# A change to a kernel

A Trainium2 kernel in Tile for eight cores. Each change is traced through the code before it is run; then its result is given, and at the end why.

## The inputs

From the reference program:

~~~python
kernel_name = 'mk_seq_preln_d1_jaxref_r4_17151c'
_drawn_inputs = setup_float32
def setup_float32(seed: int=0):
    np.random.seed(seed)
    _w = jnp.asarray
    def _L0_attn_setup():
        import jax, jax.numpy as jnp
        import numpy as np
        DIM_MODEL = 512
        DQK = 64
        DV = 64
        NUM_HEADS = 32
        NUM_GROUPS = 8
        H_PER_G = NUM_HEADS // NUM_GROUPS
        ROPE_THETA = 10000.0
        RMS_EPS = 1e-06
        def _rope(x):
            d = x.shape[-1]
            s = x.shape[-2]
            inv_freq = 1.0 / ROPE_THETA ** (jnp.arange(0, d, 2, dtype=jnp.float32) / d)
            ang = jnp.arange(s, dtype=jnp.float32)[:, None] * inv_freq[None, :]
            cos, sin = (jnp.cos(ang), jnp.sin(ang))
            x1, x2 = (x[..., :d // 2], x[..., d // 2:])
            return jnp.concatenate([x1 * cos - x2 * sin, x2 * cos + x1 * sin], axis=-1)
        key = jax.random.key(0)
        k1, k2, k3 = jax.random.split(key, 3)
        b, s = (2, 512)
        concat = NUM_HEADS * DQK + NUM_GROUPS * (DQK + DV)
        x = jax.random.normal(k1, (b, s, DIM_MODEL), dtype=jnp.float32)
        w_in = jax.random.normal(k2, (concat, DIM_MODEL), dtype=jnp.float32) * DIM_MODEL ** (-0.5)
        w_out = jax.random.normal(k3, (DIM_MODEL, NUM_HEADS * DV), dtype=jnp.float32) * (NUM_HEADS * DV) ** (-0.5)
        rms_w = jnp.ones((DIM_MODEL,), dtype=jnp.float32)
        return {'x': x, 'w_in': w_in, 'w_out': w_out, 'rms_w': rms_w}
    _L0_attn_in = _L0_attn_setup()
    def _L0_ffn_setup():
        import jax, jax.numpy as jnp
        import numpy as np
        D_MODEL = 512
        D_EXPERT = 2048
        EPS = 1e-08
        def ternary_quant(w):
            scale = jnp.mean(jnp.abs(w)) + EPS
            q = jnp.clip(jnp.round(w / scale), -1.0, 1.0) * scale
            return w + jax.lax.stop_gradient(q - w)
        key = jax.random.key(0)
        k_x, k_up, k_gate, k_down = jax.random.split(key, 4)
        std_in = 1.0 / np.sqrt(D_MODEL)
        std_exp = 1.0 / np.sqrt(D_EXPERT)
        return {'x': jax.random.normal(k_x, (4, 512, D_MODEL), dtype=jnp.float32), 'W_up': jax.random.normal(k_up, (D_EXPERT, D_MODEL), dtype=jnp.float32) * std_in, 'W_gate': jax.random.normal(k_gate, (D_EXPERT, D_MODEL), dtype=jnp.float32) * std_in, 'W_down': jax.random.normal(k_down, (D_MODEL, D_EXPERT), dtype=jnp.float32) * std_exp}
    _L0_ffn_in = _L0_ffn_setup()
    _d = {'L0_attn_x': _L0_attn_in['x'], 'L0_attn_w_in': _L0_attn_in['w_in'], 'L0_attn_w_out': _L0_attn_in['w_out'], 'L0_attn_rms_w': _L0_attn_in['rms_w'], 'L0_ffn_W_up': _L0_ffn_in['W_up'], 'L0_ffn_W_gate': _L0_ffn_in['W_gate'], 'L0_ffn_W_down': _L0_ffn_in['W_down']}
    _x0 = _d['L0_attn_x']
    _d['L0_attn_x'] = jax.random.normal(jax.random.fold_in(jax.random.key(0), 1), (1, 2048, 512), dtype=_x0.dtype)
    del _x0
    return _d
def setup_float32(seed=0):
    import zlib
    import numpy as np
    out = dict(_drawn_inputs(seed))
    spreads = {'L0_attn_rms_w': (1.0, 0.6)}
    factors = {}
    for name, (base, spread) in spreads.items():
        noise = np.random.default_rng([zlib.crc32(name.encode()), seed]).standard_normal(out[name].shape)
        drawn = base * np.exp(spread * noise) if base else spread * noise
        out[name] = jnp.asarray(drawn.astype(out[name].dtype))
    for name, factor in factors.items():
        out[name] = (out[name] * factor).astype(out[name].dtype)
    return out
def setup_inputs():
    return {k: jnp.asarray(v).astype(jnp.bfloat16) for k, v in setup_float32(0).items()}
~~~

## The kernel

This version passes the check below. Parts that the changes do not touch are left out, as marked.

~~~python
import numpy as np
from concourse import mybir
import concourse.bass as bass
from concourse.kernels.custom_comms.mesh import tile_mesh_allgather_device, tile_mesh_alltoall_device
F = mybir.ActivationFunctionType
A = mybir.AluOpType
BF = mybir.dt.bfloat16
F32 = mybir.dt.float32
I32 = mybir.dt.int32
X = mybir.AxisListType.X
G = [list(range(8))]
CORES = ("core_a", "core_b", "hbm")
# ... lines 13 to 19 left out
def _tables():
# ... lines 21 to 27 left out
    rope = np.stack([cos, sin], axis=1).astype(np.float32)
# ... lines 29 to 39 left out
    tri = (q >= k).astype(np.float32)
    misc = np.concatenate([eye, pq, pk, tri], axis=1)
    return rope, misc
def kernel(tc, ins, outs):
    nc = tc.nc
    x = ins["L0_attn_x"][0]
    w_in, w_out, rms = ins["L0_attn_w_in"], ins["L0_attn_w_out"], ins["L0_attn_rms_w"]
    W_up, W_gate, W_down = ins["L0_ffn_W_up"], ins["L0_ffn_W_gate"], ins["L0_ffn_W_down"]
    out = outs[0][0]
    rope_np, misc_np = _tables()
# ... lines 50 to 72 stand in the diff
            out=wi[:, 0:2, :],
            in_=w_in[bass.ds(pid * 256, 256), :].rearrange("(a p) d -> p a d", p=128),
        )
        rope = sb.tile([128, 4, 2, 512], BF, name="rope")
        wu = sb.tile([128, 2, 512], BF, name="wu")
        wg = sb.tile([128, 2, 512], BF, name="wg")
        wd = sb.tile([128, 4, 256], BF, name="wd")
        wo = sb.tile([128, 4, 256], BF, name="wo")
        ones = sb.tile([128, 128], F32, name="ones")
        nc.gpsimd.memset(ones[:], 1.0)
# ... lines 83 to 200 stand in the diff
                u = dict(c=c, hd=hd)
                gs = [[(4 * c, 0, 0), (4 * c + 1, 1, 0), (4 * c + 3, 3, 384)], [(4 * c + 2, 2, 0)]]
                gs += [[(j, 0, 0), (j + 1, 0, 0)] for j in range(0, 4 * c, 2)]
                for i, g in enumerate(gs):
                    groups.append(dict(u=u, g=g, gi=i, first=i == 0, last=i == len(gs) - 1))
                units.append(u)
        osbs = {}
        def row_max(u, ntri, eyef):
            c, hd = u["c"], u["hd"]
            m, hi = hd // 2, hd % 2
            qq = (qS, qT) if hi else (qT, qS)
            nm = wk.tile([128, 4], F32, tag="nm")
            for i in range(4):
                qb = 4 * c + i
                parts = []
                for par in range(2):
                    r = slice(64 * par, 64 * par + 64)
                    pairs = (qb - par) // 2 + 1
                    parts += [(par, r, a, min(a + 4, pairs)) for a in range(0, pairs, 4)]
                pm = wk.tile([128, 4], F32, tag="pm")
                for s_, (par, r, a, b) in enumerate(parts):
                    ps = pM.tile([128, 4, 128], F32, tag="mm")
                    diag = qb % 2 == par and b == qb // 2 + 1
                    nc.tensor.matmul(
                        ps[:, 0 : b - a, :],
                        lhsT=qq[par][r, m, 128 * qb : 128 * qb + 128],
                        rhs=k2[r, a:b, :],
# ... lines 228 to 231 left out
                    if diag:
                        nc.tensor.matmul(
                            ps[:, b - a - 1, :], lhsT=ntri, rhs=ident, start=False, stop=True, skip_group_check=True
                        )
                    nc.vector.tensor_reduce(
                        pm[:, s_ : s_ + 1], ps[:, 0 : b - a, :].rearrange("p a b -> p (a b)"), axis=X, op=A.max
                    )
                nc.vector.tensor_reduce(nm[:, i : i + 1], pm[:, 0 : len(parts)], axis=X, op=A.max)
            nc.vector.tensor_scalar(nm[:], nm[:], -1.0, None, A.mult)
            pt = pM.tile([4, 128], F32, tag="mm")
            nc.tensor.transpose(pt[:], nm[:], eyef)
            nmT = wk.tile([4, 128], F32, tag="nmT")
            nc.vector.tensor_copy(nmT[:], pt[:])
            return nmT
        def scores(G_, exact=None):
            u, c = G_["u"], G_["u"]["c"]
            m, hi = u["hd"] // 2, u["hd"] % 2
            qq = (qS, qT) if hi else (qT, qS)
            S = pS.tile([128, 2, 512], F32, tag="S")
            for j, q0, col in G_["g"]:
                par = j % 2
                r = slice(64 * par, 64 * par + 64)
                nc.tensor.matmul(
                    S[:, par, col : col + 512 - 128 * q0],
                    lhsT=k2[r, j // 2, :],
                    rhs=qq[par][r, m, 512 * c + 128 * q0 : 512 * c + 512],
                    start=(col == 0),
                    stop=exact is None,
                    skip_group_check=True,
                )
                if exact is None:
                    continue
                nmT, ntri, eyef = exact
                for q_ in range(q0, 4):
                    cc = col + 128 * (q_ - q0)
                    o = S[:, par, cc : cc + 128]
                    if j == 4 * c + q_:
                        nc.tensor.matmul(o, lhsT=ident, rhs=ntri, start=False, stop=False, skip_group_check=True)
                    nc.tensor.matmul(
                        o,
                        lhsT=eyef[0:4, q_ : q_ + 1].to_broadcast([4, 128]),
                        rhs=nmT[:],
                        start=False,
                        stop=True,
                        skip_group_check=True,
                    )
            P = wk.tile([128, 2, 512], BF, tag="P", bufs=5)
            G_["P"] = P
            if G_["gi"] == 1:
                nc.scalar.activation(P[:, 0, 0:256], S[:, 0, 0:256], F.Exp, scale=0.125)
                if exact is None:
                    nc.vector.tensor_tensor(P[:, 0, 0:128], P[:, 0, 0:128], tri, op=A.mult)
            else:
                nc.scalar.activation(P[:], S[:], F.Exp, scale=0.125)
                if G_["gi"] == 0 and exact is None:
                    nc.vector.tensor_tensor(
                        P[:, :, 0:128], P[:, :, 0:128], tri.unsqueeze(1).to_broadcast([128, 2, 128]), op=A.mult
                    )
                    nc.vector.tensor_tensor(P[:, 1, 384:512], P[:, 1, 384:512], tri, op=A.mult)
        def values(G_):
            u, P = G_["u"], G_["P"]
            c, hd = u["c"], u["hd"]
            if G_["first"]:
                O0 = pO.tile([128, 4, 65], F32, tag="O0")
                O1 = pO.tile([128, 4, 65], F32, tag="O1")
                u["O"] = (O0, O1)
            O = u["O"]
            for j, q0, col in G_["g"]:
                for q_ in range(q0, 4):
                    cc = col + 128 * (q_ - q0)
                    for r in range(2):
                        rr = slice(64 * r, 64 * r + 64)
                        nc.tensor.matmul(
                            O[r][:, q_, :],
                            lhsT=P[rr, j % 2, cc : cc + 128],
                            rhs=vaug[rr, j, :],
                            start=(G_["first"] and j == 4 * c and q_ == 0),
                            stop=(G_["last"] and j == G_["g"][-1][0]),
                            skip_group_check=True,
                        )
            if not G_["last"]:
                return
            if hd == 0:
# ... lines 315 to 328 stand in the diff
                op=A.mult,
# ... lines 330 to 341 stand in the diff
        ab1 = sb.tile([128, 3], F32, name="ab1")
# ... lines 343 to 349 stand in the diff
        def scales():
            for i, w in enumerate((wu, wg, wd)):
# ... lines 352 to 357 stand in the diff
            nc.vector.tensor_scalar(sc[:], ps[:], 1.0 / (2048 * 512), 1e-8, A.mult, A.add)
            nc.vector.tensor_scalar(thr[:, 0, :], sc[:], 0.5, None, A.mult)
            nc.vector.tensor_scalar(thr[:, 1, :], sc[:], -0.5, None, A.mult)
            nc.vector.tensor_scalar(scl[:, 0:1], sc[:, 0:1], -0.5, None, A.mult)
            nc.vector.tensor_tensor(scl[:, 1:2], sc[:, 1:2], sc[:, 2:3], op=A.mult)
            nc.vector.tensor_tensor(scl[:, 1:2], scl[:, 1:2], scl[:, 0:1], op=A.mult)
        def prep_wo():
            woTo = wk.tile([128, 2, 512], BF, tag="wTo")
            for a in range(2):
# ... lines 367 to 411 stand in the diff
                    lhsT=oR[T][i // 8][:, i % 8, :],
                    rhs=woT[:, i % 8, i // 8, :],
# ... lines 414 to 542 stand in the diff
        cnt1 = wk.tile([128, 1], F32, tag="cnt1", bufs=1)
        flag = wk.tile([128, 1], I32, tag="flag", bufs=1)
        dflat = den[:].rearrange("p a b c -> p (a b c)")
        nc.vector.tensor_scalar(safe[:], dflat, 1e26, None, A.is_lt)
        nc.vector.scalar_tensor_tensor(safe[:], dflat, 1e-22, safe[:], A.is_gt, A.mult)
        nc.vector.tensor_reduce(cnt[:], safe[:], axis=X, op=A.add)
        tile_mesh_allgather_device(tc, cntR[:], cnt[:], "R p k -> S p R k", replica_groups=G, stream="f")
        nc.vector.tensor_reduce(cnt1[:], cntR[:].rearrange("p r k -> p (r k)"), axis=X, op=A.add)
        pf = pM.tile([128, 1], F32, tag="mm")
        nc.tensor.matmul(pf[:], lhsT=ones[:], rhs=cnt1[:], start=True, stop=True)
        nc.vector.tensor_scalar(flag[:], pf[:], 65535.5, None, A.is_lt)
        unsafe = nc.values_load(flag[0:1, 0:1], min_val=0, max_val=1)
        with tc.If(unsafe > 0):
            ntri_t = wk.tile([128, 128], BF, tag="ntri", bufs=1)
            nc.vector.tensor_scalar(ntri_t[:], tri, -1.0, 1e30, A.add, A.mult)
            eyef = wk.tile([128, 128], F32, tag="eyef", bufs=1)
            nc.vector.tensor_copy(eyef[:], ident)
            for G_ in groups:
                u = G_["u"]
                if G_["first"]:
                    u["max"] = row_max(u, ntri_t[:], eyef[:])
                scores(G_, (u["max"], ntri_t[:], eyef[:]))
# ... lines 565 to 568 stand in the diff
~~~

## The check

Each version is built for the chip and then run in the instruction-level simulator with its race detector on. The run must end, and the outputs must be finite and agree with the reference within bounds. A version can fail by a data race, a semaphore race, a deadlock, NaN or inf, wrong values, a read of memory that it has not written, or a refusal by the build. The simulator fills memory that was never written with NaN and refuses most reads of bytes that still belong to an earlier tile. Tile gives a tile its slot at its first write; tiles of one tag take their slots in the order in which the code first writes them, while other ready work may be reordered; a deadlock over slots is found when the kernel is built. The race detector takes semaphore waits and drains, with what follows from them, as order. Queue order serves between TensorE's matmuls and transposes, except in the row-tile case below; on another engine it does not order a compute instruction's write after an earlier compute instruction's read, whatever the distance. It also counts as data races, when nothing orders them, two engines on one PSUM bank and 32-partition quadrant, reads included; two matmuls from different row tiles of one tiling mode into one bank and quadrant; and two Pool instructions in which different Q7 cores both read or both write the same 16 partitions, the cores being counted from each operand's start partition. A wait on an engine's compute instruction covers its earlier compute instructions. Most reads of SBUF or PSUM bytes last written under another tensor's name are refused, padding included.

## Change 1, to the kernel above

~~~diff
--- before.py
+++ after.py
@@ -50,23 +50,31 @@
     import ml_dtypes
     rope_d = nc.inline_tensor(rope_np.astype(ml_dtypes.bfloat16), name="rope_tab")
     misc_d = nc.inline_tensor(misc_np.astype(ml_dtypes.bfloat16), name="misc_tab")
-    pid = nc.sync.partition_id()
-    pid_a = nc.scalar.partition_id()
     sb = tc.sbuf_pool(name="sb", bufs=1)
     wk = tc.sbuf_pool(name="wk", bufs=2)
     with sb as sb, wk as wk, tc.psum_pool(name="pS", bufs=2) as pS, tc.psum_pool(
         name="pO", bufs=1
     ) as pO, tc.psum_pool(name="pM", bufs=2) as pM:
+        woT = sb.tile([128, 8, 2, 512], BF, name="woT")
+        x0, y0 = woT[:, 0:4, 0, :], woT[:, 0:4, 1, :]
+        for i in range(4):
+            eng = nc.scalar if i % 2 else nc.sync
+            eng.dma_start(out=x0[:, i, :], in_=x[128 * i : 128 * i + 128, :])
         misc = sb.tile([128, 4, 128], BF, name="misc")
         nc.scalar.dma_start(out=misc[:], in_=misc_d[:, :].rearrange("p (a b) -> p a b", a=4))
         ident, permq, permk, tri = (misc[:, i, :] for i in range(4))
+        pid = nc.sync.partition_id()
+        pid_a = nc.scalar.partition_id()
         xt = sb.tile([128, 2, 512], BF, name="xt")
-        nc.sync.dma_start(out=xt[:, 0, :], in_=x[bass.ds(pid * 128, 128), :])
-        nc.scalar.dma_start(out=xt[:, 1, :], in_=x[bass.ds(pid_a * 128 + 1024, 128), :])
         wi = sb.tile([128, 3, 512], BF, name="wi")
+        rw = sb.tile([128, 4], BF, name="rw")
+        for c in range(4):
+            eng, p_ = (nc.scalar, pid_a) if c % 2 else (nc.sync, pid)
+            eng.dma_start(
+                out=xt[64 * (c % 2) : 64 * (c % 2) + 64, c // 2, :], in_=x[bass.ds(p_ * 64 + 512 * c, 64), :]
+            )
         nc.sync.dma_start(out=wi[0:64, 2, :], in_=w_in[bass.ds(pid * 64 + 2048, 64), :])
         nc.scalar.dma_start(out=wi[64:128, 2, :], in_=w_in[bass.ds(pid_a * 64 + 2560, 64), :])
-        rw = sb.tile([128, 4], BF, name="rw")
         with nc.allow_non_contiguous_dma(reason="512 values"):
             nc.scalar.dma_start(out=rw[:], in_=rms[:].rearrange("(k p) -> p k", p=128))
         nc.sync.dma_start(
@@ -83,118 +91,163 @@
         k2 = sb.tile([128, 8, 128], BF, name="k2")
         vaug = sb.tile([128, 16, 65], BF, name="vaug")
         nc.gpsimd.memset(vaug[:], 1.0)
-        st = sb.tile([128, 2, 6], F32, name="st")
-        mv = sb.tile([128, 2, 2], F32, name="mv")
-        vv = sb.tile([128, 2, 2], F32, name="vv")
-        rs = sb.tile([128, 2, 2], F32, name="rs")
-        y = sb.tile([128, 2, 512], BF, name="y")
+        st = sb.tile([128, 6, 6], F32, name="st")
+        mv = sb.tile([128, 6, 2], F32, name="mv")
+        vv = sb.tile([128, 8], F32, name="vv")
+        rs = sb.tile([128, 8], F32, name="rs")
+        nb = sb.tile([128, 4], F32, name="nb")
+        rwf = sb.tile([128, 4], F32, name="rwf")
         xres = sb.tile([128, 2, 512], F32, name="xres")
-        yTo = [sb.tile([128, 4, 128], BF, name=f"yTo{i}") for i in range(2)]
-        yT = [sb.tile([128, 8, 4, 128], BF, name=f"yT{i}") for i in range(2)]
-        def rsqrt(dst, v, n):
-            h = wk.tile([128, n], I32, tag="rq_h")
+        x3res = sb.tile([64, 512], F32, name="x3res")
+        yTo = sb.tile([128, 4, 64, 4], BF, name="yTo")
+        yTs = [sb.tile([128, 2, 512, 4], BF, name=f"yT{i}") for i in range(2)]
+        def yT(c):
+            return yTs[c // 2][:, c % 2, :, :]
+        def rsqrt(dst, v, n, p=128):
+            h = wk.tile([p, n], I32, tag="rq_h")
             nc.vector.tensor_scalar(h[:], v.bitcast(I32), 1, None, A.arith_shift_right)
-            g = wk.tile([128, n], I32, tag="rq_g")
+            g = wk.tile([p, n], I32, tag="rq_g")
             nc.vector.tensor_scalar(g[:], h[:], -1.0, 1597463007.0, A.mult, A.add)
             cur = g[:].bitcast(F32)
             for it in range(3):
-                t = wk.tile([128, n], F32, tag="rq_t")
+                t = wk.tile([p, n], F32, tag="rq_t")
                 nc.vector.tensor_tensor(t[:], cur, cur, op=A.mult)
                 nc.vector.scalar_tensor_tensor(t[:], t[:], -0.5, v, A.mult, A.mult)
-                nt = wk.tile([128, n], F32, tag="rq_n")
+                nt = wk.tile([p, n], F32, tag="rq_n")
                 o = dst if it == 2 else nt[:]
                 nc.vector.scalar_tensor_tensor(o, t[:], 1.5, cur, A.add, A.mult)
                 cur = o
+        def ln_first():
+            for i in range(4):
+                nc.vector.bn_stats(st[:, i, :], x0[:, i, :])
+            for i in range(2):
+                nc.vector.bn_stats(st[:, 4 + i, :], xt[:, i, :])
+            for i in range(6):
+                nc.vector.bn_aggr(mv[:, i, :], st[:, i, :])
+            nc.vector.tensor_scalar(vv[:, 0:6], mv[:, :, 1], 1.0 + 1e-6, 1e-11, A.mult, A.add)
+            nc.vector.tensor_scalar(vv[:, 6:8], mv[:, 4:6, 1], 1e-5, None, A.add)
+            rsqrt(rs[:], vv[:], 8)
+            nc.vector.scalar_tensor_tensor(nb[:], mv[:, 0:4, 0], -1.0, rs[:, 0:4], A.mult, A.mult)
+            for i in range(4):
+                if i % 2:
+                    nc.scalar.activation(y0[:, i, :], x0[:, i, :], F.Identity, bias=nb[:, i : i + 1], scale=rs[:, i : i + 1])
+                else:
+                    nc.vector.tensor_scalar(
+                        y0[:, i, :], x0[:, i, :], mv[:, i, 0:1], rs[:, i : i + 1], A.subtract, A.mult
+                    )
+            for i in range(4):
+                pt = pM.tile([128, 4, 128], BF, tag="mm")
+                for k in range(4):
+                    nc.tensor.transpose(pt[:, k, :], y0[:, i, 128 * k : 128 * k + 128], ident)
+                dst = yT(0)[:, 128 * i : 128 * i + 128, :].rearrange("p t k -> p k t")
+                if i % 2:
+                    nc.scalar.activation(dst, pt[:], F.Copy)
+                else:
+                    nc.vector.tensor_copy(dst, pt[:])
         gathered = []
-        for i in range(2):
-            nc.vector.bn_stats(st[:, i, :], xt[:, i, :])
-            nc.vector.bn_aggr(mv[:, i, :], st[:, i, :])
-            nc.vector.tensor_scalar(vv[:, i, 0:1], mv[:, i, 1:2], 1.0 + 1e-6, 1e-11, A.mult, A.add)
-            nc.vector.tensor_scalar(vv[:, i, 1:2], mv[:, i, 1:2], 1e-5, None, A.add)
-            rsqrt(rs[:, i, :], vv[:, i, :], 2)
-            nc.vector.tensor_scalar(y[:, i, :], xt[:, i, :], mv[:, i, 0:1], rs[:, i, 0:1], A.subtract, A.mult)
+        def ln_own(i):
+            y = wk.tile([128, 512], BF, tag="y2")
+            nc.vector.tensor_scalar(
+                y[:], xt[:, i, :], mv[:, 4 + i, 0:1], rs[:, 4 + i : 5 + i], A.subtract, A.mult
+            )
             pt = pM.tile([128, 4, 128], BF, tag="mm")
             for k in range(4):
-                nc.tensor.transpose(pt[:, k, :], y[:, i, 128 * k : 128 * k + 128], ident)
-            gathered.append(nc.vector.tensor_copy(yTo[i][:], pt[:]))
-            tile_mesh_allgather_device(tc, yT[i][:], yTo[i][:], "R p k t -> S p R k t", replica_groups=G, stream="y")
-        def later(load, i):
-            tc.add_manual_dep(
-                load.ins,
-                gathered[i].ins.name,
-                mybir.DependencyInfo(mybir.DependencyClass.Sync, mybir.DependencyReason.DATA),
-                reason="bulk load behind the gather",
-            )
+                nc.tensor.transpose(pt[:, k, :], y[:, 128 * k : 128 * k + 128], ident)
+            for c in ((1,) if i == 0 else (2, 3)):
+                h = 64 * (c % 2)
+                gathered.append(
+                    nc.vector.tensor_copy(yTo[:, c, :, :].rearrange("p t k -> p k t"), pt[:, :, h : h + 64])
+                )
+                tile_mesh_allgather_device(
+                    tc,
+                    yT(c).rearrange("p (r t) k -> p r t k", r=8),
+                    yTo[:, c, :, :],
+                    "R p t k -> S p R t k",
+                    replica_groups=G,
+                    stream="y",
+                )
         wqT = sb.tile([128, 4, 256], BF, name="wqT")
         wkT = sb.tile([128, 4, 128], BF, name="wkT")
         wvT = sb.tile([128, 4, 64], BF, name="wvT")
-        rwb = rw[:].unsqueeze(2)
-        for a in (2, 0, 1):
-            pt = pM.tile([128, 4, 128], BF, tag="mm")
-            for k in range(4):
-                nc.tensor.transpose(pt[:, k, :], wi[:, a, 128 * k : 128 * k + 128], permq if a < 2 else permk)
-            if a < 2:
-                nc.vector.tensor_tensor(
-                    wqT[:, :, 128 * a : 128 * a + 128], pt[:], rwb.to_broadcast([128, 4, 128]), op=A.mult
-                )
-            else:
-                r64 = rwb.to_broadcast([128, 4, 64])
-                nc.vector.tensor_tensor(wkT[:, :, 0:64], pt[:, :, 0:64], r64, op=A.mult)
-                nc.vector.tensor_copy(wkT[:, :, 64:128], wkT[:, :, 0:64])
-                nc.vector.tensor_tensor(wvT[:, :, :], pt[:, :, 64:128], r64, op=A.mult)
-        nc.sync.dma_start(out=rope[:, 0, :, :], in_=rope_d[:, :, 0:512])
-        for c in range(1, 4):
-            later(nc.sync.dma_start(out=rope[:, c, :, :], in_=rope_d[:, :, 512 * c : 512 * c + 512]), 1)
-        for t, w in ((wu, W_up), (wg, W_gate), (wd, W_down), (wo, w_out)):
-            later(nc.sync.dma_start(out=t[:], in_=w[:, :].rearrange("(a p) d -> p a d", p=128)), 1)
+        def prep_in():
+            nc.scalar.activation(rwf[:], rw[:], F.Copy)
+            for a in (2, 0, 1):
+                pt = pM.tile([128, 4, 128], BF, tag="mm")
+                for k in range(4):
+                    nc.tensor.transpose(pt[:, k, :], wi[:, a, 128 * k : 128 * k + 128], permq if a < 2 else permk)
+                for k in range(4):
+                    f = rwf[:, k : k + 1]
+                    if a < 2:
+                        nc.scalar.activation(wqT[:, k, 128 * a : 128 * a + 128], pt[:, k, :], F.Copy, scale=f)
+                    else:
+                        nc.scalar.activation(wkT[:, k, 0:64], pt[:, k, 0:64], F.Copy, scale=f)
+                        nc.scalar.activation(wvT[:, k, :], pt[:, k, 64:128], F.Copy, scale=f)
+                if a == 2:
+                    nc.scalar.activation(wkT[:, :, 64:128], wkT[:, :, 0:64], F.Copy)
+        for c in range(4):
+            nc.sync.dma_start(out=rope[:, c, :, :], in_=rope_d[:, :, 512 * c : 512 * c + 512])
+        for t, w in ((wo, w_out), (wu, W_up), (wg, W_gate), (wd, W_down)):
+            nc.sync.dma_start(out=t[:], in_=w[:, :].rearrange("(a p) d -> p a d", p=128))
+        pend = []
+        def flush():
+            for e in list(pend):
+                e.pop(0)()
+                if not e:
+                    pend.remove(e)
+        def drain():
+            while pend:
+                flush()
         qT = sb.tile([128, 2, 2048], BF, name="qT")
         qS = sb.tile([128, 2, 2048], BF, name="qS")
         swap = [i ^ 16 for i in range(32)]
         def proj(c, m):
-            src, o = yT[c // 2], 4 * (c % 2)
             cs = slice(512 * c, 512 * c + 512)
             ps = pM.tile([128, 512], F32, tag="mm")
             for k in range(4):
                 w = wkT[:, k, :] if m == 2 else wqT[:, k, 128 * m : 128 * m + 128]
-                nc.tensor.matmul(ps[:], lhsT=w, rhs=src[:, o : o + 4, k, :], start=(k == 0), stop=(k == 3))
+                nc.tensor.matmul(ps[:], lhsT=w, rhs=yT(c)[:, :, k], start=(k == 0), stop=(k == 3))
+            def post():
+                raw = wk.tile([128, 512], BF, tag="raw")
+                nc.scalar.activation(raw[:], ps[:], F.Copy)
+                t1 = wk.tile([128, 512], BF, tag="t1")
+                nc.gpsimd.tensor_tensor(t1[:], raw[:], rope[:, c, 0, :], op=A.mult)
+                def rot():
+                    sw = wk.tile([128, 512], BF, tag="sw")
+                    nc.vector.stream_shuffle(sw[:].bitcast(F32), raw[:].bitcast(F32), swap)
+                    t2 = wk.tile([128, 512], BF, tag="t2")
+                    nc.vector.tensor_tensor(t2[:], sw[:], rope[:, c, 1, :], op=A.mult)
+                    if m == 2:
+                        for par in range(2):
+                            r = slice(64 * par, 64 * par + 64)
+                            v1 = t1[r, :].rearrange("p (a b n) -> p a b n", a=2, b=2)[:, :, par, :]
+                            v2 = t2[r, :].rearrange("p (a b n) -> p a b n", a=2, b=2)[:, :, par, :]
+                            nc.vector.tensor_tensor(k2[r, 2 * c : 2 * c + 2, :], v1, v2, op=A.add)
+                    else:
+                        nc.vector.tensor_tensor(qT[:, m, cs], t1[:], t2[:], op=A.add)
+                        nc.vector.tensor_copy(qS[0:64, m, cs], qT[64:128, m, cs])
+                        nc.vector.tensor_copy(qS[64:128, m, cs], qT[0:64, m, cs])
+                pend.append([rot])
+            pend.append([post])
             yield 1.05
-            raw = wk.tile([128, 512], BF, tag="raw")
-            nc.scalar.activation(raw[:], ps[:], F.Copy)
-            sw = wk.tile([128, 512], BF, tag="sw")
-            nc.vector.stream_shuffle(sw[:].bitcast(F32), raw[:].bitcast(F32), swap)
-            t1 = wk.tile([128, 512], BF, tag="t1")
-            nc.gpsimd.tensor_tensor(t1[:], raw[:], rope[:, c, 0, :], op=A.mult)
-            t2 = wk.tile([128, 512], BF, tag="t2")
-            nc.vector.tensor_tensor(t2[:], sw[:], rope[:, c, 1, :], op=A.mult)
-            if m == 2:
-                for par in range(2):
-                    r = slice(64 * par, 64 * par + 64)
-                    v1 = t1[r, :].rearrange("p (a b n) -> p a b n", a=2, b=2)[:, :, par, :]
-                    v2 = t2[r, :].rearrange("p (a b n) -> p a b n", a=2, b=2)[:, :, par, :]
-                    nc.vector.tensor_tensor(k2[r, 2 * c : 2 * c + 2, :], v1, v2, op=A.add)
-            else:
-                nc.vector.tensor_tensor(qT[:, m, cs], t1[:], t2[:], op=A.add)
-                nc.vector.tensor_copy(qS[0:64, m, cs], qT[64:128, m, cs])
-                nc.vector.tensor_copy(qS[64:128, m, cs], qT[0:64, m, cs])
         def kv(c):
-            src, o = yT[c // 2], 4 * (c % 2)
             yield from proj(c, 2)
             pv = pM.tile([128, 4, 64], F32, tag="mm")
             for t in range(4):
                 for k in range(4):
                     nc.tensor.matmul(
                         pv[:, t, :],
-                        lhsT=src[:, o + t, k, :],
+                        lhsT=yT(c)[:, 128 * t : 128 * t + 128, k],
                         rhs=wvT[:, k, :],
                         start=(t == 0 and k == 0),
                         stop=(k == 3),
                         skip_group_check=True,
                     )
-            nc.vector.tensor_copy(vaug[:, 4 * c : 4 * c + 4, 0:64], pv[:])
+            pend.append([lambda: nc.vector.tensor_copy(vaug[:, 4 * c : 4 * c + 4, 0:64], pv[:])])
             yield 0.55
         den = sb.tile([128, 4, 4, 4], F32, name="den")
-        oT = [[sb.tile([128, 8, 128], BF, name=f"oT{i}{p}") for p in range(2)] for i in range(2)]
-        oR = [[sb.tile([128, 8, 128], BF, name=f"oR{i}{p}") for p in range(2)] for i in range(2)]
+        NT = (128, 64, 64)
+        oT = [[sb.tile([128, 8, n], BF, name=f"oT{i}{p}") for p in range(2)] for i, n in enumerate(NT)]
+        oR = [[sb.tile([128, 8, n], BF, name=f"oR{i}{p}") for p in range(2)] for i, n in enumerate(NT)]
         units, groups = [], []
         for c in range(4):
             for hd in range(4):
@@ -315,14 +368,15 @@
                 osb = wk.tile([128, 4, 256], BF, tag="osb")
                 osbs[c] = osb
             osb = osbs[c]
+            osum = wk.tile([128, 4, 65], F32, tag="osum")
             ohi = wk.tile([128, 4, 65], F32, tag="ohi")
             nc.vector.tensor_copy(ohi[:], O[1][:])
-            osum = wk.tile([128, 4, 65], F32, tag="osum")
             nc.vector.tensor_tensor(osum[:], O[0][:], ohi[:], op=A.add)
             nc.gpsimd.tensor_copy(den[:, c, hd, :], osum[:, :, 64])
             rc = wk.tile([128, 4], F32, tag="rc")
             nc.vector.reciprocal(rc[:], osum[:, :, 64])
-            nc.gpsimd.tensor_tensor(
+            eng = nc.vector if (c, hd) == (3, 3) else nc.gpsimd
+            eng.tensor_tensor(
                 osb[:, :, 64 * hd : 64 * hd + 64],
                 osum[:, :, 0:64],
                 rc[:].unsqueeze(2).to_broadcast([128, 4, 64]),
@@ -330,12 +384,19 @@
             )
         def pair_out(c, p):
             osb = osbs[c]
+            T = max(0, c - 1)
             pt = pM.tile([128, 4, 128], BF, tag="mm")
             for i in range(4):
                 nc.tensor.transpose(pt[:, i, :], osb[:, i, 128 * p : 128 * p + 128], ident)
-            nc.vector.tensor_copy(oT[c // 2][p][:, 4 * (c % 2) : 4 * (c % 2) + 4, :], pt[:])
-            if c % 2:
-                tile_mesh_alltoall_device(tc, oR[c // 2][p][:], oT[c // 2][p][:], replica_groups=G, stream="a")
+            def post():
+                h = 64 if c == 1 else 0
+                nc.vector.tensor_copy(
+                    oT[T][p][:, :, h : h + 64].rearrange("p (a b) t -> p a b t", b=2),
+                    pt[:].rearrange("p a (b t) -> p a b t", b=2),
+                )
+                if c > 0:
+                    tile_mesh_alltoall_device(tc, oR[T][p][:], oT[T][p][:], replica_groups=G, stream="a")
+            pend.append([post])
             yield 0.3
         ab = sb.tile([128, 3], F32, name="ab")
         abR = sb.tile([128, 8, 3], F32, name="abR")
@@ -343,7 +404,6 @@
         thr = sb.tile([128, 2, 3], F32, name="thr")
         sc = sb.tile([128, 3], F32, name="sc")
         scl = sb.tile([128, 2], F32, name="scl")
-        woT = sb.tile([128, 8, 2, 512], BF, name="woT")
         wuT = sb.tile([128, 8, 4, 256], BF, name="wuT")
         wgT = sb.tile([128, 8, 4, 256], BF, name="wgT")
         wdT = sb.tile([128, 8, 2, 512], BF, name="wdT")
@@ -352,6 +412,7 @@
                 ja = wk.tile([128, 1024], BF, tag="tg", bufs=1)
                 nc.scalar.activation(ja[:], w[:].rearrange("p a b -> p (a b)"), F.Abs, accum_out=ab[:, i : i + 1])
             tile_mesh_allgather_device(tc, abR[:], ab[:], "R p k -> S p R k", replica_groups=G, stream="w")
+        def scales2():
             nc.vector.tensor_reduce(ab1[:], abR[:].rearrange("p r k -> p k r"), axis=X, op=A.add)
             ps = pM.tile([128, 3], F32, tag="mm")
             nc.tensor.matmul(ps[:], lhsT=ones[:], rhs=ab1[:], start=True, stop=True)
@@ -367,45 +428,64 @@
                 pt = pM.tile([128, 4, 128], BF, tag="mm")
                 for m in range(4):
                     nc.tensor.transpose(pt[:, m, :], wo[:, m, 128 * a : 128 * a + 128], ident)
-                nc.vector.tensor_copy(woTo[:, a, :], pt[:].rearrange("p a b -> p (a b)"))
-            tile_mesh_allgather_device(tc, woT[:], woTo[:], "R p a m -> S p R a m", replica_groups=G, stream="w")
-            yield 0.6
+                def post(a=a, pt=pt):
+                    nc.vector.tensor_copy(woTo[:, a, :], pt[:].rearrange("p a b -> p (a b)"))
+                    if a == 1:
+                        tile_mesh_allgather_device(
+                            tc, woT[:], woTo[:], "R p a m -> S p R a m", replica_groups=G, stream="w"
+                        )
+                pend.append([post])
+                yield 0.3
+        tq = []
+        def ternary(i):
+            w = (wu, wg, wd)[i]
+            g = wk.tile([128, 1024], BF, tag="tg", bufs=1)
+            wf = w[:].rearrange("p a b -> p (a b)")
+            nc.vector.tensor_scalar(g[:], wf, thr[:, 0, i : i + 1], None, A.is_gt)
+            nc.vector.scalar_tensor_tensor(wf, wf, thr[:, 1, i : i + 1], g[:], A.is_lt, A.subtract)
+            tq.append(wf)
         def prep_ffn():
-            tq = []
-            for i, w in enumerate((wu, wg, wd)):
-                g = wk.tile([128, 1024], BF, tag="tg", bufs=1)
-                q = w[:].rearrange("p a b -> p (a b)")
-                wf = w[:].rearrange("p a b -> p (a b)")
-                nc.vector.tensor_scalar(g[:], wf, thr[:, 0, i : i + 1], None, A.is_gt)
-                nc.vector.scalar_tensor_tensor(q, wf, thr[:, 1, i : i + 1], g[:], A.is_lt, A.subtract)
-                tq.append(q)
-            for i, (dst, allw) in enumerate(((None, wuT), (None, wgT))):
-                dst = wk.tile([128, 4, 256], BF, tag="wTo")
+            for i, allw in enumerate((wuT, wgT, wdT)):
+                pend.append([lambda: ternary(i)])
+                yield -3
+                drain()
+                dst = wk.tile([128, 1024], BF, tag="wTo")
                 for a in range(2):
                     pt = pM.tile([128, 4, 128], BF, tag="mm")
                     for k in range(4):
-                        nc.tensor.transpose(pt[:, k, :], tq[i][:, 512 * a + 128 * k : 512 * a + 128 * k + 128], ident)
-                    nc.vector.tensor_copy(dst[:, :, 128 * a : 128 * a + 128], pt[:])
-                tile_mesh_allgather_device(tc, allw[:], dst[:], "R p k e -> S p R k e", replica_groups=G, stream="w")
-                yield 0.6
-            wdTo = wk.tile([128, 2, 512], BF, tag="wTo")
-            for a in range(2):
-                pt = pM.tile([128, 4, 128], BF, tag="mm")
-                for m in range(4):
-                    nc.tensor.transpose(pt[:, m, :], tq[2][:, 256 * m + 128 * a : 256 * m + 128 * a + 128], ident)
-                nc.vector.tensor_copy(wdTo[:, a, :], pt[:].rearrange("p a b -> p (a b)"))
-            tile_mesh_allgather_device(tc, wdT[:], wdTo[:], "R p a m -> S p R a m", replica_groups=G, stream="w")
-            yield 0.6
-        gat = [t[:].rearrange("p r k t -> p r (k t)") for t in yT]
-        x1s = [sb.tile([128, 512], F32, name=f"x1_{i}") for i in range(2)]
-        y2Ts = [sb.tile([128, 4, 128], BF, name=f"y2T{i}") for i in range(2)]
+                        s_ = 512 * a + 128 * k if i < 2 else 256 * k + 128 * a
+                        nc.tensor.transpose(pt[:, k, :], tq[i][:, s_ : s_ + 128], ident)
+                    def post(a=a, pt=pt, dst=dst, i=i, allw=allw):
+                        if i < 2:
+                            d = dst[:].rearrange("p (k e) -> p k e", k=4)
+                            nc.vector.tensor_copy(d[:, :, 128 * a : 128 * a + 128], pt[:])
+                        else:
+                            d = dst[:].rearrange("p (a m) -> p a m", a=2)
+                            nc.vector.tensor_copy(d[:, a, :], pt[:].rearrange("p a b -> p (a b)"))
+                        if a == 1:
+                            pat = "R p k e -> S p R k e"
+                            tile_mesh_allgather_device(tc, allw[:], d, pat, replica_groups=G, stream="w")
+                    pend.append([post])
+                    yield 0.3
+        gat = [
+            yTs[0][:].rearrange("p a t k -> p (a t k)").rearrange("p (r d) -> p r d", r=8),
+            yTs[1][0:64].rearrange("p a t k -> p (a t k)").rearrange("p (r d) -> p r d", r=8),
+            yTs[0][0:64].rearrange("p a t k -> p (a t k)").rearrange("p (r d) -> p r d", r=8),
+        ]
+        x1s = [sb.tile([n, 512], F32, name=f"x1_{i}") for i, n in enumerate(NT)]
+        y2Ts = [sb.tile([128, 4, n], BF, name=f"y2T{i}") for i, n in enumerate(NT)]
+        xress = [xres[:, 0, :], xres[0:64, 1, :], x3res[:]]
         def residual():
             for i in range(2):
-                nc.vector.tensor_scalar(xres[:, i, :], xt[:, i, :], mv[:, i, 0:1], rs[:, i, 1:2], A.subtract, A.mult)
+                nc.vector.tensor_scalar(
+                    xres[:, i, :], xt[:, i, :], mv[:, 4 + i, 0:1], rs[:, 6 + i : 7 + i], A.subtract, A.mult
+                )
                 nc.gpsimd.tensor_tensor(xres[:, i, :], xres[:, i, :], xt[:, i, :], op=A.add)
+            nc.gpsimd.tensor_copy(x3res[:], xres[64:128, 1, :])
         def outproj(T):
+            n = NT[T]
             x1 = x1s[T][:]
-            po = pM.tile([128, 512], F32, tag="mm")
+            po = pM.tile([n, 512], F32, tag="mm")
             for i in range(16):
                 nc.tensor.matmul(
                     po[:],
@@ -414,129 +494,175 @@
                     start=(i == 0),
                     stop=(i == 15),
                 )
-                if i % 4 == 3:
+                if i == 3 or i == 7 or i == 11:
                     yield 1.05
-            nc.vector.tensor_tensor(x1, po[:], xres[:, T, :], op=A.add)
             st2 = wk.tile([128, 6], F32, tag="st2")
             mv2 = wk.tile([128, 2], F32, tag="mv2")
             ve = wk.tile([128, 1], F32, tag="ve")
             r2 = wk.tile([128, 1], F32, tag="r2")
-            nc.vector.bn_stats(st2[:], x1)
-            nc.vector.bn_aggr(mv2[:], st2[:])
-            nc.vector.tensor_scalar(ve[:], mv2[:, 1:2], 1e-5, None, A.add)
-            rsqrt(r2[:], ve[:], 1)
             y2 = wk.tile([128, 512], BF, tag="y2")
-            nc.vector.tensor_scalar(y2[:], x1, mv2[:, 0:1], r2[:], A.subtract, A.mult)
-            yield 0.0
-            pt = pM.tile([128, 4, 128], BF, tag="mm")
+            def p1():
+                nc.vector.tensor_tensor(x1, po[:], xress[T], op=A.add)
+            def p2():
+                nc.vector.bn_stats(st2[0:n, :], x1)
+                nc.vector.bn_aggr(mv2[0:n, :], st2[0:n, :])
+                nc.vector.tensor_scalar(ve[0:n, :], mv2[0:n, 1:2], 1e-5, None, A.add)
+            def p3():
+                rsqrt(r2[0:n, :], ve[0:n, :], 1, n)
+            def p4():
+                nc.vector.tensor_scalar(y2[0:n, :], x1, mv2[0:n, 0:1], r2[0:n, :], A.subtract, A.mult)
+            pend.append([p1, p2, p3, p4])
+            yield -6
+            drain()
+            pt = pM.tile([128, 4, n], BF, tag="mm")
             for k in range(4):
-                nc.tensor.transpose(pt[:, k, :], y2[:, 128 * k : 128 * k + 128], ident)
-            nc.vector.tensor_copy(y2Ts[T][:], pt[:])
+                nc.tensor.transpose(pt[:, k, :], y2[0:n, 128 * k : 128 * k + 128], ident[0:n, 0:n])
+            pend.append([lambda: nc.vector.tensor_copy(y2Ts[T][:], pt[:])])
             yield 0.3
         hTs = {}
-        def upgate(T, pool):
-            hT = wk.tile([128, 16, 128], BF, tag="hT", bufs=1)
+        def upgate(T, split):
+            n = NT[T]
+            hT = wk.tile([128, 16, n], BF, tag=f"hT{n}", bufs=1)
             hTs[T] = hT
-            for g in range(4):
-                if pool is pS:
+            drain()
+            per = 256 // n
+            for g in range(16 // per):
+                if split:
                     pair = pS.tile([128, 2, 512], F32, tag="S")
-                    pu, pg = pair[:, 0, :], pair[:, 1, :]
+                    pu, pg = pair[:, 0, 0:256], pair[:, 1, 0:256]
                 else:
-                    pu_t = pM.tile([128, 512], F32, tag="mm")
-                    pg_t = pM.tile([128, 512], F32, tag="mm")
-                    pu, pg = pu_t[:], pg_t[:]
+                    bank = pM.tile([128, 2, 256], F32, tag="mm")
+                    pu, pg = bank[:, 0, :], bank[:, 1, :]
                 for dst, w in ((pu, wuT), (pg, wgT)):
-                    for e in range(4):
-                        et = 4 * g + e
+                    for e in range(per):
+                        et = per * g + e
                         for k in range(4):
                             nc.tensor.matmul(
-                                dst[:, 128 * e : 128 * e + 128],
+                                dst[:, n * e : n * e + n],
                                 lhsT=w[:, et // 2, k, 128 * (et % 2) : 128 * (et % 2) + 128],
                                 rhs=y2Ts[T][:, k, :],
-                                start=(e == 0 and k == 0),
+                                start=(e == 0 and k == 0 and (split or dst is pu)),
                                 stop=(k == 3),
                                 skip_group_check=True,
                             )
-                    yield 1.05
-                th = wk.tile([128, 512], F32, tag="th")
-                nc.scalar.activation(th[:], pu, F.Tanh, scale=scl[:, 0:1])
-                uu = wk.tile([128, 512], BF, tag="uu")
-                nc.vector.scalar_tensor_tensor(uu[:], th[:], 1.0, pu, A.add, A.mult)
-                nc.vector.tensor_tensor(
-                    hT[:, 4 * g : 4 * g + 4, :].rearrange("p a b -> p (a b)"), uu[:], pg, op=A.mult
-                )
+                th = wk.tile([128, 256], F32, tag="th")
+                def p1(th=th, pu=pu):
+                    nc.scalar.activation(th[:], pu, F.Tanh, scale=scl[:, 0:1])
+                def p2(th=th, pu=pu, pg=pg, g=g):
+                    uu = wk.tile([128, 256], BF, tag="uu")
+                    nc.vector.scalar_tensor_tensor(uu[:], th[:], 1.0, pu, A.add, A.mult)
+                    nc.vector.tensor_tensor(
+                        hT[:, per * g : per * g + per, :].rearrange("p a b -> p (a b)"), uu[:], pg, op=A.mult
+                    )
+                pend.append([p1, p2])
+                yield 1.05
         def down(T):
-            hT = hTs[T]
-            pd = pM.tile([128, 512], F32, tag="mm")
+            n, hT = NT[T], hTs[T]
+            drain()
+            pd = pM.tile([n, 512], F32, tag="mm")
             for e in range(16):
                 nc.tensor.matmul(
                     pd[:], lhsT=hT[:, e, :], rhs=wdT[:, e // 2, e % 2, :], start=(e == 0), stop=(e == 15)
                 )
-                if e % 4 == 3:
+                if e == 3 or e == 7 or e == 11:
                     yield 1.05
-            x2 = wk.tile([128, 512], BF, tag="x2")
-            nc.vector.scalar_tensor_tensor(x2[:], pd[:], scl[:, 1:2], x1s[T][:], A.mult, A.add)
-            tile_mesh_allgather_device(tc, gat[T], x2[:], "R p d -> S p R d", replica_groups=G, stream="o")
-            nc.sync.dma_start(
-                out=out[1024 * T : 1024 * T + 1024, :].rearrange("(r t) d -> t r d", r=8), in_=gat[T]
-            )
+            def post():
+                x2 = wk.tile([128, 512], BF, tag="x2")
+                nc.vector.scalar_tensor_tensor(x2[0:n, :], pd[:], scl[0:n, 1:2], x1s[T][:], A.mult, A.add)
+                tile_mesh_allgather_device(tc, gat[T], x2[0:n, :], "R p d -> S p R d", replica_groups=G, stream="o")
+                for h in range(n // 64):
+                    c = h if T == 0 else T + 1
+                    nc.sync.dma_start(
+                        out=out[512 * c : 512 * c + 512, :].rearrange("(r t) d -> t r d", r=8),
+                        in_=gat[T][64 * h : 64 * h + 64],
+                    )
+            pend.append([post])
+            yield 1.05
         def q(c):
             yield from proj(c, 0)
             yield from proj(c, 1)
         def run(*gens):
             for g in gens:
                 for _ in g:
-                    pass
+                    while len(pend) > 1:
+                        flush()
         fill = [
-            [0, 5, kv(1)],
-            [0, 7, q(1)],
-            [6, 99, prep_wo()],
+            [0, 4, kv(1)],
+            [0, 6, q(1)],
+            [2, 99, prep_wo()],
             [8, 19, kv(2)],
             [8, 21, q(2)],
-            [12, 99, prep_ffn()],
+            [14, 99, prep_ffn()],
             [24, 43, kv(3)],
             [24, 45, q(3)],
-            [34, 99, outproj(0)],
-            [40, 99, upgate(0, pM)],
-            [40, 99, down(0)],
+            [30, 99, outproj(0)],
+            [36, 99, upgate(0, False)],
+            [36, 99, down(0)],
+            [54, 99, outproj(1)],
+            [56, 99, upgate(1, False)],
+            [56, 99, down(1)],
         ]
         n = len(groups)
         def step(i, forced):
             for t in fill:
                 if t[0] <= i and (not forced or t[1] <= i):
+                    while len(pend) > 1:
+                        flush()
                     cost = next(t[2], None)
                     if cost is None:
                         fill.remove(t)
                         return 0.0
+                    if cost < 0:
+                        for o in fill[fill.index(t) :]:
+                            if o is t or o[1] == 99:
+                                o[0] = max(o[0], i - cost)
+                        return 0.0
                     return cost
             return None
-        with tc.manual_schedule(engines={mybir.EngineType.PE}):
+        def fillers(i, credit):
+            while credit > 0.5:
+                cost = step(i, False)
+                if cost is None:
+                    return min(credit, 1.0)
+                credit -= cost
+            return credit
+        with tc.manual_schedule(
+            engines={mybir.EngineType.PE, mybir.EngineType.Activation, mybir.EngineType.DVE}
+        ):
+            prep_in()
+            ln_first()
             run(kv(0), q(0))
+            ln_own(0)
+            drain()
+            ln_own(1)
             scores(groups[0])
             scores(groups[1])
             credit = 0.0
             for i in range(n):
                 if i == 2:
                     scales()
+                if i == 10:
+                    scales2()
                 if i == 26:
                     residual()
                 while step(i, True) is not None:
                     pass
                 if i + 2 < n:
+                    if groups[i + 2]["first"] and groups[i + 2]["u"]["hd"] == 0:
+                        drain()
                     scores(groups[i + 2])
-                values(groups[i])
+                flush()
+                credit += 0.5
                 G_ = groups[i]
+                if G_["first"]:
+                    credit = fillers(i, credit)
+                values(G_)
                 if G_["last"] and G_["u"]["hd"] % 2:
                     fill.insert(0, [i + 2 if i + 2 < n else i, i + 4, pair_out(G_["u"]["c"], G_["u"]["hd"] // 2)])
-                credit += 0.6 if i < 24 else 0.4
-                while credit > 0.5:
-                    cost = step(i, False)
-                    if cost is None:
-                        credit = min(credit, 1.0)
-                        break
-                    credit -= cost
+                credit = fillers(i, credit)
             run(*[t[2] for t in fill])
-            run(outproj(1), upgate(1, pS), down(1))
+            run(outproj(2), upgate(2, True), down(2))
+            drain()
         safe = wk.tile([128, 64], F32, tag="safe", bufs=1)
         cnt = wk.tile([128, 1], F32, tag="cnt", bufs=1)
         cntR = wk.tile([128, 8, 1], F32, tag="cntR", bufs=1)
@@ -565,4 +691,7 @@
                 values(G_)
                 if G_["last"] and u["hd"] % 2:
                     run(pair_out(u["c"], u["hd"] // 2))
-            run(outproj(0), outproj(1), upgate(0, pM), down(0), upgate(1, pS), down(1))
+                    drain()
+            for T in range(3):
+                run(outproj(T), upgate(T, True), down(T))
+                drain()
~~~

### Trace

1. Hunks in order.
 - Loads: `woT` moves up and its slices serve as `x0`, `y0`. `xt` is filled by four 64-row DMAs.
 - Layer norm: `st`/`mv`/`vv`/`rs` are widened. `yTo` and `yTs` become token-major. `ln_first`, `ln_own`, `prep_in`, `pend`, `flush` and `drain` are new.
 - `proj`, `kv`, `pair_out`, `prep_wo`, `prep_ffn` queue their PSUM readers in `pend`.
 - `NT = (128, 64, 64)` splits `oT`, `oR`, `x1s`, `y2Ts`, `gat`. `x3res` is new, filled by a Pool copy.
 - `upgate` puts `pu` and `pg` in one `mm` bank unless `split`.
 - `scales2` runs at i = 10. The fill table changes, and ACT and DVE join the manual order.

2. Loads and layer norm. The chunk loop gives c=0 to partitions 0-63 of slot 0, c=1 to 64-127 of slot 0, and c=2, c=3 likewise in slot 1, so `xt` is fully written. `vv[:, 0:6]` and `vv[:, 6:8]` fill all eight columns before `rsqrt(rs[:], vv[:], 8)`. `nb` is -mean·rs, so the Identity form equals the subtract form. `ln_own(0)` takes h=64 for c=1; `ln_own(1)` takes 0 and 64. Column r·64+t of `yT(c)` is token 512c+64r+t, matching the rows loaded. `yTo[:, 0]` is unwritten but never read.

3. Does the `woT` alias lose data? `x0` and `y0` are read only in `ln_first`. The `woT` gather is traced near i = 8 on the same tile, so Tile holds it behind those reads.

4. Output split. `pair_out` sends query block a, half b to slot 2a+b; `T = max(0, c - 1)` and h give T=0 the tokens of c=0 then c=1. `down` writes `c = h if T == 0 else T + 1`. `gat[2]` reuses `yTs[0][0:64]` after the DMAs that read `gat[0]`, on the same tile. The numbers agree.

5. PSUM. `pS` takes 4 banks, `pO` 2, `pM` 2. In the unsplit `upgate`, `start=(e == 0 and k == 0 and (split or dst is pu))` clears the bank once; `pg`'s first matmul finds clear bits and overwrites, as the Trainium skill's PSUM page states for disjoint columns. The n=64 transpose uses `ident[0:n, 0:n]` at row 0 throughout, so no second row tile enters that bank.

6. Are readers always traced after writers? Groups number 8+16+24+32 = 80. With 0.5 credit per trip: kv(1) starts at i=1, and q(1) is finished by force at i=6, before `scores(groups[8])`, where `drain()` runs. q(2)'s second projection is issued at i=14, q(3)'s at i=30. `prep_ffn` starts at 16, after `scales2` at 10, and pauses to 19, 22 and 25. `outproj(0)` starts at 32, after `pair_out(1,1)` at 25; its `yield -6` resumes at 45. `upgate(0)` begins with `drain()`, so `y2Ts[0]` is written.

7. The last trip: could `outproj(2)` read `oR[2][1]` before the queued exchange is traced? `run` flushes only for `len(pend) > 1`, so a lone post would stay queued. At i=79 credit is 0.8; `pair_out(3,1)` costs 0.3, leaving 0.5. `outproj(1)` has issued three of its chunks (i = 73, 75, 77), so it, `upgate(1)` and `down(1)` remain. In `run`, `pend.append([p1, p2, p3, p4])` makes two entries and the flush traces the exchange. Only then comes `run(outproj(2), ...)`.

8. Slots under manual order. A step begins with at most one pending entry, plus possibly a held `po` or `pd`. At i=10, `scales2` takes a `pM` slot; the flush at i=9 has already issued kv(2)'s ACT reader, leaving only `rot`. Two `raw` and two `th` tiles live at once is the maximum, against `bufs=2`. No slot cycle appears. The closures in loops are run before `i` moves (`ternary`) or bind by default arguments.

9. Pool. `nc.gpsimd.tensor_copy(x3res[:], xres[64:128, 1, :])` is the only printed Pool instruction whose input and output start on different partitions. Cores are counted from each operand's start, so core 0 reads 64-79, core 1 reads 80-95, core 2 reads 96-111 and core 3 reads 112-127. Every full-height Pool `tensor_tensor` or `tensor_copy` has cores 4 to 7 reading those partitions. Writes go to 0-63 by cores 0-3, as usual.

10. Is the copy ordered after the add before it? It reads `xres[:, 1, :]`, which that add wrote, so Tile has a byte dependency and a wait, covering the earlier Pool work.

11. Is the next Pool instruction ordered after the copy? `residual()` runs at i=26. The next printed Pool compute is q(3)'s `nc.gpsimd.tensor_tensor(t1[:], raw[:], rope[:, c, 0, :], op=A.mult)` at i=29 and the `den` copy and product of the unit that ends at i=29. They wait for ACT's `raw` or DVE's `osum`, and for slots released by older readers. `x3res` is read only by `outproj(2)`'s `p1`, after the loop. DVE's `rot` at i=26 waits for kv(3)'s `t1`, issued before the copy, and `outproj(0)` needs only the add at i=0. No printed line makes ACT, DVE or Pool wait on the copy here.

12. The later instructions share no bytes with the copy that would create a dependency, so Tile's access history gives no edge. The Trainium skill's GPSIMD page says consecutive Pool instructions are no barrier between Q7 cores: a core starts its next share when its own is done. Core 4 may thus read 64-79 for the next instruction while core 0 still reads 64-79 for the copy. The check counts two different cores reading the same 16 partitions as a race, and queue order does not serve on Pool.

13. Weighing. Arithmetic, aliases, filler order and slots hold in the printed lines. The one place with nothing to close it is the partition-shifting `x3res` copy against the Pool reads that follow. Whether the builder adds an order of its own for such pairs is not shown, which leaves real doubt. The forecast is a data race between Q7 cores at that copy.

Verdict before the run: it fails with a data race (chance of passing: 42 in 100).

### Result

The version passed the check.

## Why change 1 passed

A near version read memory that it had not written, or went out of bounds:

~~~text
concourse.bass_interp.WorkerFailure: Worker process crashed during simulation: 1 (exit code 1), 2 (exit code 1), 3 (exit code 1), 4 (exit code 1), 5 (exit code 1), 6 (exit code 1), 7 (exit code 1), 8 (exit code 1)
Worker 1 raised RuntimeError: Attempt to read data for sbuf tensor qT_163 (id: 33) accessed memory that's uninitialized
(The other workers' errors are in this exception's `raised`, and on stderr.)
~~~

From that version to this one:

~~~diff
--- before.py
+++ after.py
@@ -646,9 +646,11 @@
                 if i == 26:
                     residual()
+                while step(i, True) is not None:
+                    pass
                 if i + 2 < n:
+                    if groups[i + 2]["first"] and groups[i + 2]["u"]["hd"] == 0:
+                        drain()
                     scores(groups[i + 2])
                 flush()
-                while step(i, True) is not None:
-                    pass
                 credit += 0.5
                 G_ = groups[i]
~~~

The fragile place is `scores(groups[8])`, the first read of chunk 1's `qT`, made at i = 6. From the code's lists: kv(1) yields at i = 1 and 3 and is removed by force at 4, and q(1)'s first projection is issued at 4. The flush at i = 5 runs its `post`, which queues `rot`, and only `rot` writes `qT[:, m, cs]`. The second projection comes only by force at i = 6.

Here `while step(i, True) is not None` stands above `scores(groups[i + 2])`, so that projection is queued first. That leaves two entries in `pend`, so the loop's next `step` flushes before it resumes q(1), which traces the m = 0 `rot` and the second `post`. Then `drain()`, guarded by `["first"]` and `["hd"] == 0`, traces the m = 1 `rot` that is left, all before the read. Tile takes a dependency from trace order, so the read then waits.

In the near version the forced loop stands after `scores` and `flush()`, and no drain precedes them. With the same fill list, the scores of group 8 (hd 0, m 0) read `qT` columns from 512 on while the m = 0 `rot` is still pending. Nothing written exists to wait for. That fits "tensor qT_163 ... uninitialized"; the message gives neither columns nor group, but by the counts above group 8's is the first read of `qT` columns that nothing has written.

On a chip. No chip run of this version is shown, and a pass in the simulator leaves that open.

The trace in hindsight. Step 12 is where the forecast went wrong: "Tile's access history gives no edge". Steps 9 to 11 showed that the `x3res` copy counts its cores from partition 64 on its input. They found no printed byte dependency to the next Pool read, and step 12 took that as no order at all. The run reported no race, so under the simulator some order held; the printed lines do not show which. Likely Tile or the collective helpers supply it, since all semaphores here are generated and none is written in the kernel. Step 13 saw this doubt and still forecast the race; a missing edge in unseen generated waits was no finding.

Step 6 did visit the decisive place and gave the right i = 6 and `drain()`. Its counts of 14 for q(2), and 16, 19, 22 for `prep_ffn`, recount correctly. It did not say that the forced loop, through the flush inside `step`, or the drain would each trace the m = 0 `rot` before this read, so that only a version without both fails here; nor did it rank this as the riskiest read.

Step 7 miscounts. `outproj(1)` issues its three chunks at i = 71, 73 and 75 and reaches its `yield -6` at 77, and the credit at 79 is 1.5. A second `step` at 79 therefore finds two pending entries and its flush traces the exchange there, not in `run`; the conclusion that it precedes `outproj(2)` stands. Step 11 places kv(3)'s `rot` at 26, but the flush inside `step` already traces it at 25.

To carry over. When a change queues a tile's writers as closures to be traced later, run the queue by hand up to each first read and find the line that empties it before that read is traced, because Tile cannot make a read wait for a write traced after it.
